# A change to a kernel

A Trainium2 kernel in raw Bass. Each change is traced through the code before it is run; then its result is given, and at the end why.

## The inputs

From the reference program:

~~~python
kernel_name = 'mk_conv_preact_d2_conv_nchw256_r4_3fde74'
~~~

The reference program's inputs, by name, type and shape:

~~~text
x: float32 [32, 64, 56, 56]
L0_conv_w1: float32 [32, 32, 3, 3]
L0_conv_w2: float32 [32, 32, 3, 3]
L0_conv_g1: float32 [32]
L0_conv_b1: float32 [32]
L0_conv_g2: float32 [64]
L0_conv_b2: float32 [64]
L0_conv_g3: float32 [32]
L0_conv_b3: float32 [32]
L1_conv_dw_w: float32 [64, 1, 3, 3]
L1_conv_dw_b: float32 [64]
L1_conv_om_w: float32 [216, 64]
L1_conv_om_b: float32 [216]
L1_conv_vp_w: float32 [64, 64]
L1_conv_vp_b: float32 [64]
L1_conv_op_w: float32 [64, 64]
~~~

## The kernel

This version passes the check below. Parts that the changes do not touch are left out, as marked.

~~~python
from contextlib import ExitStack
import numpy as np
import concourse.bass as bass
from concourse import mybir
f32 = mybir.dt.float32
i32 = mybir.dt.int32
bf16 = mybir.dt.bfloat16
ALU = mybir.AluOpType
ACT = mybir.ActivationFunctionType
AX = mybir.AxisListType
H = W = 56
HW = H * W
C = 64
CO = 32
S = 2
HH = H // 2
HALF = HH * W
TAPS = 9
# ... lines 19 to 21 left out
CN = CR * W
# ... lines 23 to 27 left out
G = 8
GK = G * TAPS
OMC = 3 * GK
LANES = 128
BR = 4
NT = H // BR
TN = BR * W
PIECES = 4
PIECE = HW // PIECES
BN3 = 448
BNP = PIECE // 2
BANK = 512
XL = 64
GS = 4
# ... lines 42 to 44 left out
PC = BR * RT * 2
LINE = GS * 12 * PC + PC
SEEN = 12 * PC
QB = 36
QC = 64
VSLOT = 7
TP = 2 * W
# ... lines 52 to 55 left out
def wait(eng, sem, value):
    if not isinstance(value, int) or value > 0:
        eng.wait_ge(sem, value)
def l0_passes(nc, x, w1t, w2t, par, con, l1_d, l2_d, x3_d, ab3, pairs):
    ctx = ExitStack()
    with ctx:
        def sb(name, shape, dt=f32):
            return ctx.enter_context(nc.sbuf_tensor(name, shape, dt))
# ... lines 64 to 92 left out
        cv = [ctx.enter_context(nc.psum_tensor(f"cv{c}", [128, 512], f32)) for c in range(NCH)]
# ... lines 94 to 98 left out
        def load_x(eng, p, done):
            for h in range(2):
                for s in range(S):
                    at = 64 * h + CO * s
# ... lines 103 to 108 left out
        def rows(ap):
            return ap.rearrange("p (r w) -> p r w", w=W)
# ... lines 111 to 117 left out
        def conv_chunk(pe, layer, u, c, done):
            for k in range(TAPS):
                for j in range(PARTS):
                    for h in range(2):
                        r = HH * h + CR * c + k // 3
                        mm = pe.matmul(cv[c][64 * h:64 * h + 64, 0:CN], wb[:, layer, j, k, :],
                                       cin[:, u, r:r + CR, k % 3:k % 3 + W],
                                       start=(k == 0 and j == 0), stop=(k == TAPS - 1 and j == PARTS - 1))
            mm.then_inc(done, 1)
        def evacuate(act, u, c, conv, conv_at, done):
            act.wait_ge(conv, conv_at)
            act.activation(lt[:, u, CN * c:CN * (c + 1)], cv[c][:, 0:CN], ACT.Copy).then_inc(done, 1)
# ... lines 130 to 137 left out
        with nc.Block() as block:
            @block.sync
            def _(sp):
# ... lines 141 to 143 left out
                for t in range(2):
                    for s in range(S):
                        at, oc = 64 * t + CO * s, CO * s + 16 * t
                        sp.dma_start(wf[at:at + CO, :, oc:oc + 16], w1t[:, :, 16 * t:16 * t + 16]).then_inc(w_in, 16)
                sp.wait_ge(w_zero, 2)
                for t in range(2):
                    for s in range(S):
                        for q in range(2):
                            at = 64 * t + CO * s + 16 * q
                            oc = CO * s + 16 * q
                            sp.dma_start(wf[at:at + 16, :, oc:oc + 16],
# ... lines 155 to 182 left out
        with nc.Block() as block:
            @block.sync
            def _(sp):
# ... lines 186 to 188 left out
                def step(p, u, last):
                    if not last:
# ... lines 191 to 213 left out
            def _(dve):
# ... lines 215 to 230 left out
                def group_stats(p, u):
                    gp = ps[:, 0:4].rearrange("p (t k) -> p t k", t=2)
                    dve.wait_ge(grp_ok, p + 1)
                    dve.tensor_copy(st_c[:, bass.ts(p, 1), :, :].rearrange("p a t k -> p (a t) k"), rhs[:, :, :])
# ... lines 235 to 244 left out
                def moments(p, u):
                    dve.wait_ge(leaky_ok, p + 1)
                    for c in range(NCH):
                        dve.bn_stats(st_l[:, bass.ts(p, 1), c, :].rearrange("p a f -> p (a f)"),
# ... lines 249 to 253 left out
                    dve.tensor_copy(st_g[:, bass.ts(p, 1), :, :].rearrange("p a k t -> p (a k) t"), gs[:, u, :, :])
                    dve.wait_ge(cross_ok, p + 1)
                    dve.tensor_copy(st_x[:, bass.ts(p, 1)], cross[:, u:u + 1]).then_inc(used_ok, 1)
                    dve.wait_ge(used_ok, p + 1)
                def step(p, i, u, last):
                    if not last:
# ... lines 260 to 281 left out
            def _(act):
                def signs(p, i, u):
                    act.wait_ge(neg_ok, p + 1)
                    wait(act, signs_in[u], NS * i)
                    for t in range(2):
                        a = act.activation(sg[:, u, t, :, 1:1 + W],
                                           rows(x_of(p, t)),
                                           ACT.Sign, bias=gs[:, u, 3, t:t + 1])
                    a.then_inc(sign_ok, 1)
                def step(p, i, u, last):
                    wait(act, l1_out[u], 16 * i)
                    for c in range(NCH):
                        if c == 2 and not last:
# ... lines 295 to 303 left out
            def _(pe):
                def groups(p):
                    pe.wait_ge(rhs_ok, p + 1)
                    wait(pe, var_ok, p)
                    pe.matmul(ps[:, 0:4], avg[:, 0, :], rhs[:, :, :], start=True, stop=True).then_inc(grp_ok, 1)
                def step(p, i, u, last):
                    pe.wait_ge(signs_in[u], NS * i + NS)
                    for c in range(NCH):
                        if c == 2 and not last:
                            groups(p + 1)
                        wait(pe, evac_ok, NCH * (p - 1) + c + 1)
# ... lines 315 to 327 left out
        with nc.Block() as block:
            @block.vector
            def _(dve):
# ... lines 331 to 336 left out
                def ts(out, a, s1, s2, op0, op1=ALU.bypass):
                    then(dve.tensor_scalar(out, a, s1, s2, op0, op1))
# ... lines 339 to 342 left out
                for t, mean, square in ((0, MA, EA), (1, MB, EB)):
# ... lines 344 to 347 left out
                    ts(vv[:, 1, :], cm, -2.0, None, ALU.mult)
# ... lines 349 to 355 left out
                    ts(c(mean), c(mean), 1.0 / pairs, None, ALU.mult)
                    ts(c(square), c(square), 1.0 / pairs, None, ALU.mult)
                tt(vv[:, 2, :], st_x[:, :], st_g[:, :, 2, 0], ALU.mult)
                then(dve.tensor_reduce(c(ELA), vv[:, 2, :], AX.X, ALU.add))
                ts(c(ELA), c(ELA), 1.0 / (pairs * HALF), None, ALU.mult)
# ... lines 361 to 384 left out
                for t, scale, shift in ((0, SCA, KA), (1, SCB, KB)):
                    gm, gr = st_g[:, :, 0, t], st_g[:, :, 2, t]
                    ts(aff[:, :, 2 * t], gr, c(scale), None, ALU.mult)
                    tt(vv[:, 0, :], aff[:, :, 2 * t], gm, ALU.mult)
                    ts(aff[:, :, 2 * t + 1], vv[:, 0, :], -1.0, c(shift), ALU.mult, ALU.add)
# ... lines 390 to 414 left out
        with nc.Block() as block:
            @block.sync
            def _(sp):
                def load_l1(p, u):
                    wait(sp, x3a_ok, p - 1)
                    sp.dma_start(lin[:, u, :], l1_d[p, :, :]).then_inc(l1_in[u], 16)
                def x3_and_signs(p, u):
                    sp.wait_ge(sign2_ok, p + 1)
                    move_signs(sp, u, signs2[u])
                    for h in range(2):
                        for s in range(S):
                            at = 64 * h + CO * s
                            sp.dma_start(
                                x3_d[S * p + s, :, h * HALF:(h + 1) * HALF].rearrange("(o t) f -> o t f", t=2),
                                xt[at:at + CO, buf(p), :, :].rearrange("p a t f -> p (a t) f")).then_inc(x3_out[u], 16)
                def step(p, u, last):
                    if not last:
                        x3_and_signs(p + 1, 1 - u)
                    sp.wait_ge(leaky2_ok, p + 1)
                    for h in range(2):
                        sp.dma_start(l2_d[bass.ts(p, 1), :, h * HALF:(h + 1) * HALF].rearrange("a q f -> (a q) f"),
# ... lines 436 to 461 left out
            def _(dve):
                def x3a(p, i, u):
                    wait(dve, sign2_ok, p - 1)
                    dve.tensor_copy(af[:, u, :], aff[:, bass.ts(p, 1), :].rearrange("p a k -> p (a k)")).then_inc(af_ok, 1)
# ... lines 466 to 469 left out
                def leaky(p, i, u):
# ... lines 471 to 474 left out
                    for c in range(NCH):
                        b = dve.bn_stats(st_l[:, bass.ts(p, 1), c, :].rearrange("p a f -> p (a f)"),
# ... lines 477 to 479 left out
                def step(p, i, u, last):
                    if not last:
# ... lines 482 to 490 left out
            def _(act):
                def x3_and_signs(p, i, u):
# ... lines 493 to 502 left out
                    wait(act, signs2[u], NS * i)
                    act.activation(sg[:, u, 1, :, 1:1 + W], rows(x_of(p, 1)), ACT.Sign)
                    settle(act)
                    act.wait_ge(x3a_ok, p + 1)
                    act.activation(sg[:, u, 0, :, 1:1 + W], rows(x_of(p, 0)),
                                   ACT.Sign).then_inc(sign2_ok, 1)
                def step(p, i, u, last):
                    wait(act, l2_out[u], NL * i)
                    for c in range(NCH):
                        if c == 1 and not last:
# ... lines 513 to 521 left out
            def _(pe):
                def step(p, i, u):
                    pe.wait_ge(signs2[u], NS * i + NS)
                    for c in range(NCH):
                        wait(pe, evac2_ok, NCH * (p - 1) + c + 1)
# ... lines 527 to 565 left out
def l1_pass(nc, x, x3_d, l2_d, ab3, flag, con3, wts3, omb, vpb, w_d, v_d, out, pairs):
    ctx = ExitStack()
    with ctx:
        def sb(name, shape, dt=f32):
            return ctx.enter_context(nc.sbuf_tensor(name, shape, dt))
        def sem(name):
            return ctx.enter_context(nc.semaphore(name))
        def pm(name, cols):
            return ctx.enter_context(nc.psum_tensor(name, [128, cols], f32))
        N = NT * pairs
        cst = sb("cst", [128, 2, 128])
        wts = sb("wts", [128, W3])
        ombt = sb("ombt", [LANES, OMC])
        vbt = sb("vbt", [LANES, 2, C])
        smat = sb("smat", [128, CT, 128])
        y = sb("y", [128, 2, HW])
        x3h = sb("x3h", [128, 2, PIECE])
        l2h = sb("l2h", [128, 2, PIECE])
        xp = sb("xp", [128, PW * PW + 8])
        omin = sb("omin", [128, 2, BR, XL])
        dwt = sb("dwt", [128, 2, TAPS, TN])
# ... lines 587 to 593 stand in the diff
        vbd = sb("vbd", [128, S, 2, VSLOT, GS, G, BR * 2])
        vsb = sb("vsb", [LANES, 2, GS, G, BR * 2])
        accs = sb("accs", [128, 2, TN])
        bn3 = sb("bn3", [128, 2 * PIECES, BN_F])
        mv3 = sb("mv3", [128, 2])
        rh3 = sb("rh3", [128, 2])
        g3 = sb("g3", [128, 4])
        eps = sb("eps3", [128, 2])
        spare = sb("spare3", [128, 1])
        minus1 = sb("minus1", [LANES, 1])
# ... lines 604 to 611 stand in the diff
        dww = wts[:, OMC + 3 * C:OMC + 3 * C + TAPS]
        dwb = wts[:, OMC + 3 * C + TAPS:W3]
        con_in, cleared3, band_clear, shifts, lines_in = map(sem, ("con3_in", "cleared3", "band_clear", "shifts", "lines_in"))
        with nc.Block() as block:
# ... lines 616 to 628 left out
            def _(dve):
# ... lines 630 to 633 left out
                for e in range(CT):
                    c = 2 - e
                    lo, hi = max(0, c), min(W, W + c)
# ... lines 637 to 656 left out
        om_ready, om_ok, abs_ok, hat_ok, mh_ok, pr_ok, mg1_ok, mg_ok = map(sem, (
            "om_ready", "om_ok", "abs_ok", "hat_ok", "mh_ok", "pr_ok", "mg1_ok", "mg_ok"))
        win_ok, wst_ok, amat_ok, accs_ok, misc_ready, misc_ok, carried, passed = map(sem, (
            "win_ok", "wst_ok", "amat_ok", "accs_ok", "misc_ready", "misc_ok", "carried", "passed"))
        act_passed = sem("act_passed")
        w_out, a_in, v_out = ([sem(f"{n}{u}") for u in range(2)] for n in ("w_out", "a_in", "v_out"))
        vb_in = [sem(f"vb_in{u}") for u in range(VSLOT)]
        out_ok = [sem(f"out_ok{k}") for k in range(PIECES)]
        ENDS = [(PIECE * (k + 1) - 1) // TN for k in range(PIECES)]
        LOAD_AT = (0, 1, 2, 4)
        SUM_AT = (1, 2, 3, 5)
        STATS_AT, GROUPS_AT, NORM_AT = 7, 8, 9
        STORE_AT = {7: (0, 0), 10: (0, 1), 0: (1, 2), 3: (1, 3)}
        def near(i, j, n, first, last):
            if (last and j + n >= NT) or (first and j + n < 0):
                return None
            return i + (j + n) // NT, (j + n) % NT
        def turn(i, j, per=2):
            return NT // per * i + j // per
        def phase(i, j):
            return NT * i + j + 5
        with nc.Block() as block:
            @block.sync
            def _(sp):
                def load_piece(q, k):
                    at = slice(PIECE * k, PIECE * (k + 1))
                    wait(sp, y_ok, PIECES * q + k - 1)
                    sp.sem_inc(passed)
                    wait(sp, out_ok[k], 16 * S * (q - 1))
                    sp.sem_inc(passed)
                    for s in range(S):
                        sp.dma_start(y[64 * s:64 * s + 64, bass.ts(q % 2, 1), at].rearrange("p a f -> p (a f)"),
                                     x[S * q + s, :, at]).then_inc(xl_in[k % 2], 16)
                        sp.dma_start(x3h[64 * s:64 * s + 64, k % 2, :], x3_d[S * q + s, :, at]).then_inc(xl_in[k % 2], 16)
                        sp.dma_start(l2h[64 * s:64 * s + CO, k % 2, :],
                                     l2_d[bass.ts(q, 1), CO * s:CO * (s + 1), at].rearrange("a c f -> (a c) f")).then_inc(xl_in[k % 2], 16)
                def store_piece(q, k):
                    at = slice(PIECE * k, PIECE * (k + 1))
                    sp.wait_ge(misc_ok, phase(q, ENDS[k] + 3) + 1)
                    sp.sem_inc(passed)
                    for s in range(S):
                        sp.dma_start(out[S * q + s, :, at],
                                     y[64 * s:64 * s + 64, bass.ts(q % 2, 1), at].rearrange("p a f -> p (a f)")).then_inc(out_ok[k], 16)
                def read_weights(i, j):
                    u = j % 2
                    sp.wait_ge(w_out[u], 16 * (turn(i, j) + 1))
                    sp.sem_inc(passed)
                    wait(sp, amat_ok, NT * i + j - 1)
                    lines = w_d[u, :]
                    for b in range(W // 8):
                        qb, m = b // 4, b % 4
                        seen = bass.AP(lines.tensor, lines.offset + 8 * b * LINE, [[SEEN, 32], [XL * LINE, S], [1, SEEN]])
                        at = (QB * qb + 8 * m) * PC
                        sp.dma_start(abuf[32 * m:32 * m + 32, u, :, at:at + SEEN], seen).then_inc(a_in[u], 16)
                def write_values(i, j):
                    u = j % 2
                    sp.wait_ge(misc_ok, NT * i + j + 2)
                    sp.sem_inc(passed)
                    wait(sp, vb_in[(j - 2) % VSLOT], 4 * 16 * (2 * i + (j - 2) // VSLOT + 1))
                    sp.dma_start(v_d[u, :].rearrange("(l z) -> l z", l=LANES), vsb[:, u, :, :, :].rearrange("l g c z -> l (g c z)")).then_inc(v_out[u], 16)
                def read_values(i, j):
# ... lines 718 to 720 left out
                    wait(sp, amat_ok, NT * i + j - VSLOT + 2)
                    rows = v_d[u, :]
                    for g in range(GS):
                        src = bass.AP(rows.tensor, rows.offset + BR * 2 * G * g, [[BR * C, 32], [32 * BR * C, 2 * S], [1, BR * 2 * G]])
                        to = vbd[g:g + 125:4, :, :, j % VSLOT, g, :, :].rearrange("p s b c z -> p (s b) (c z)")
                        sp.dma_start(to, src).then_inc(vb_in[j % VSLOT], 16)
                def step(i, j, first, last):
                    n = near(i, j, 2, first, last)
                    if n:
                        read_values(*n)
                    n = near(i, j, 3, first, last)
                    if n:
                        write_values(*n)
                    if not last and j in LOAD_AT:
                        load_piece(i + 1, LOAD_AT.index(j))
                    read_weights(i, j)
                    if j in STORE_AT:
                        back, k = STORE_AT[j]
                        if not (first and back):
                            store_piece(i - back, k)
                for k in range(PIECES):
# ... lines 742 to 746 left out
                for j in range(NT):
                    step(0, j, True, False)
                with sp.Fori(1, pairs - 1) as i:
                    for j in range(NT):
                        step(i, j, False, False)
                for j in range(NT):
                    step(pairs - 1, j, False, True)
                for k in range(2, PIECES):
                    store_piece(pairs - 1, k)
                for k in range(PIECES):
                    sp.wait_ge(out_ok[k], 16 * S * pairs)
            @block.vector
            def _(dve):
                def sum_piece(q, k):
                    at = slice(PIECE * k, PIECE * (k + 1))
                    yk = y[:, bass.ts(q % 2, 1), at].rearrange("p a f -> p (a f)")
                    dve.wait_ge(xl_in[k % 2], 6 * 16 * (PIECES // 2 * q + k // 2 + 1))
                    dve.scalar_tensor_tensor(out=yk, in0=yk, scalar=ab3[:, 1:2], in1=x3h[:, k % 2, :],
                                             op0=ALU.add, op1=ALU.add).then_inc(b3_ok, 1)
                    dve.wait_ge(b3_ok, PIECES * q + k + 1)
                    dve.scalar_tensor_tensor(out=yk, in0=l2h[:, k % 2, :], scalar=ab3[:, 0:1], in1=yk,
                                             op0=ALU.mult, op1=ALU.add).then_inc(y_ok, 1)
                    dve.wait_ge(y_ok, PIECES * q + k + 1)
                    dve.tensor_copy(spare[:, :], cst[:, 0, 0:1])
                    for c in range(2):
                        part = slice(PIECE * k + BNP * c, PIECE * k + BNP * (c + 1))
                        dve.bn_stats(bn3[:, 2 * k + c, :], y[:, bass.ts(q % 2, 1), part].rearrange("p a f -> p (a f)")).then_inc(bn3_ok, 1)
                def channel_stats(q):
                    dve.wait_ge(bn3_ok, 2 * PIECES * (q + 1))
# ... lines 776 to 782 left out
                def group_stats(q):
                    dve.tensor_scalar(g3[:, 0:1], misc[:, 480:481], -1.0, None, ALU.mult).then_inc(neg3_ok, 1)
                    dve.wait_ge(neg3_ok, q + 1)
                    dve.tensor_tensor(g3[:, 1:2], misc[:, 480:481], g3[:, 0:1], ALU.mult).then_inc(sq4_ok, 1)
                    dve.wait_ge(sq4_ok, q + 1)
                    dve.tensor_tensor(g3[:, 1:2], g3[:, 1:2], misc[:, 481:482], ALU.add).then_inc(vr3_ok, 1)
                    return dve.tensor_copy(spare[:, :], cst[:, 0, 0:1])
                def copy_values(i, j):
# ... lines 791 to 799 stand in the diff
                    dve.wait_ge(om_ready, NT * i + j + 1)
                    dve.tensor_tensor(
                        oms[:, j % 2, :, :].rearrange("q w (k g) -> q w k g", g=G),
                        om_p[:, :].rearrange("q (k z) -> q k z", k=BR)[:, :, 0:OMC].rearrange("q k (w g) -> q w k g", g=G),
                        ombt[:, :].rearrange("q (w g) -> q w g", g=G).unsqueeze(2).broadcast_to([LANES, 3 * TAPS, BR, G]),
                        ALU.add).then_inc(om_ok, 1)
                def mask_hats(i, j):
                    wait(dve, pr_ok, 3 * (NT * i + j))
                    dve.wait_ge(hat_ok, NT * i + j + 1)
                    dve.tensor_tensor(mh[:, :, :, :],
                                      oms[:, j % 2, 2 * TAPS:3 * TAPS, :].unsqueeze(1).broadcast_to([LANES, 3, TAPS, BR * G]),
                                      ht[:, j % 2, :, 0:TAPS, :], ALU.mult).then_inc(mh_ok, 1)
                def products(i, j):
# ... lines 813 to 826 stand in the diff
                        ins = group_stats(group)
                    if output:
                        ins = add_output(*output)
                    if value:
                        ins = copy_values(*value)
                    ins.then_inc(misc_ok, 1)
                def step(i, j, first, last):
                    n = near(i, j, 2, first, last)
                    if n:
                        copy_om(*n)
                    n = near(i, j, 1, first, last)
                    if n:
                        mask_hats(*n)
                        products(*n)
                    read_misc(phase(i, j), i + 1 if j == GROUPS_AT and not last else None,
                              near(i, j, 4, first, last), near(i, j, -3, first, last))
                    if not last:
                        if j in SUM_AT:
                            sum_piece(i + 1, SUM_AT.index(j))
                        if j == STATS_AT:
                            channel_stats(i + 1)
                for k in range(PIECES):
                    sum_piece(0, k)
                channel_stats(0)
                read_misc(0, group=0)
                for j in range(4):
                    read_misc(j + 1, value=(0, j))
# ... lines 854 to 857 left out
                for j in range(NT):
                    step(0, j, True, False)
                with dve.Fori(1, pairs - 1) as i:
                    for j in range(NT):
                        step(i, j, False, False)
                for j in range(NT):
                    step(pairs - 1, j, False, True)
                for j in range(3):
                    read_misc(N + j + 5, output=(pairs - 1, NT + j - 3))
            @block.gpsimd
            def _(pool):
                def deviation(q):
                    pool.wait_ge(vr3_ok, q + 1)
                    wait(pool, xp_ok, q)
                    pool.tensor_tensor(g3[:, 2:3], g3[:, 1:2], eps[:, 0:1], ALU.add).then_inc(ep3_ok, 1)
                    pool.wait_ge(ep3_ok, q + 1)
# ... lines 874 to 876 left out
                def depthwise(i, j):
# ... lines 878 to 881 left out
                    pool.tensor_tensor(d[:, 0:2, :], d[:, 0:2, :], d[:, 2:4, :], ALU.add).then_inc(dw2_ok, 1)
                    pool.wait_ge(dw2_ok, n + 1)
                    pool.tensor_tensor(d[:, 0, :], d[:, 0, :], d[:, 1, :], ALU.add).then_inc(dw3_ok, 1)
                    wait(pool, om_ready, n - 1)
# ... lines 886 to 912 stand in the diff
                    for j in range(NT):
                        step(i, j, False, False)
                for j in range(NT):
                    step(pairs - 1, j, False, True)
            @block.scalar
            def _(act):
                def normalise(q):
                    act.wait_ge(nb3_ok, q + 1)
                    wait(act, misc_ready, phase(q, 0) - 4)
                    act.activation(image[:, 1:1 + H, 1:1 + W],
                                   y[:, bass.ts(q % 2, 1), :].rearrange("p a (r w) -> p (a r) w", w=W),
                                   ACT.Identity, scale=g3[:, 2:3], bias=g3[:, 3:4]).then_inc(xp_ok, 1)
                def taps(i, j):
                    wait(act, dw_ok, NT * i + j - 1)
                    act.wait_ge(xp_ok, i + 1)
                    for k in range(TAPS):
                        r = BR * j + k // 3
                        ins = act.activation(dwt[:, j % 2, k, :].rearrange("p (r w) -> p r w", w=W),
                                             image[:, r:r + BR, k % 3:k % 3 + W],
                                             ACT.Identity, scale=dww[:, k:k + 1], bias=dwb if k == TAPS - 1 else 0.0)
                    ins.then_inc(tap_ok, 1)
                def hats(i, j):
                    t, u = NT * i + j, j % 2
                    off = oms[:, u, 0:2 * TAPS, :]
                    wait(act, pr_ok, 3 * (t - 1))
# ... lines 938 to 941 left out
                    act.activation(hj[:, :, :], ht[:, u, 1, :, :], ACT.Relu, bias=minus1[:, :], accum_out=far[:, bass.ts(t, 1)])
                    act.activation(ht[:, u, 1, :, :], ht[:, u, 1, :, :], ACT.Identity, scale=-1.0, bias=1.0)
                    act.activation(ht[:, u, 0, :, :], off, ACT.Relu, scale=-1.0).then_inc(hat_ok, 1)
                def copy_weights(i, j):
                    u = j % 2
                    wait(act, w_out[u], 16 * turn(i, j))
                    act.wait_ge(win_ok, NT * i + j + 1)
                    for h, cells in ((0, 3), (1, 2)):
                        n = cells * BR * RT
                        ins = act.activation(
                            wst[:, u, :, 120 * h:120 * h + 2 * n].rearrange("p g (m b) -> p m g b", b=2),
                            win_p[:, BANK * h:BANK * h + 8 * n].rearrange("p (m b g) -> p m g b", b=2, g=GS), ACT.Copy)
                    ins.then_inc(wst_ok, 1)
                def write_weights(i, j):
                    u = j % 2
                    act.wait_ge(wst_ok, NT * i + j + 1)
                    act.sem_inc(act_passed)
                    wait(act, a_in[u], 7 * 16 * turn(i, j))
                    lines = w_d[u, :].rearrange("(l z) -> l z", z=LINE)[:, 0:GS * SEEN].rearrange("l (g q) -> l g q", q=SEEN)
                    act.dma_start(lines[:, :, 0:BAND], wst[:, u, :, :]).then_inc(w_out[u], 16)
                def copy_acc(i, j):
# ... lines 963 to 969 stand in the diff
                        copy_acc(*n)
                    n = near(i, j, 2, first, last)
                    if n:
                        hats(*n)
                    copy_weights(i, j)
                    write_weights(i, j)
                    if not last and j == NORM_AT:
                        normalise(i + 1)
                    n = near(i, j, 5, first, last)
                    if n:
                        taps(*n)
# ... lines 981 to 985 left out
                for j in range(NT):
                    step(0, j, True, False)
                with act.Fori(1, pairs - 1) as i:
                    for j in range(NT):
                        step(i, j, False, False)
                for j in range(NT):
                    step(pairs - 1, j, False, True)
                for j in range(3):
                    copy_acc(pairs - 1, NT + j - 3)
            @block.tensor
            def _(pe):
                def groups(q):
                    pe.wait_ge(rh3_ok, q + 1)
                    return pe.matmul(misc[:, 480:482], cst[:, 0, :], rh3[:, :], start=True, stop=True)
                def values(i, j):
                    pe.wait_ge(xp_ok, i + 1)
# ... lines 1002 to 1008 stand in the diff
                def project(i, j):
# ... lines 1010 to 1016 stand in the diff
                def write_misc(p, group=None, value=None, output=None):
                    wait(pe, misc_ok, p)
                    if output:
                        mm = project(*output)
                    if value:
                        mm = values(*value)
                    if group is not None:
                        mm = groups(group)
                    mm.then_inc(misc_ready, 1)
                def offsets(i, j):
                    t = NT * i + j
                    pe.wait_ge(dw_ok, t + 1)
                    wait(pe, om_ok, t)
                    pe.sem_inc(carried)
                    for k, s in ((0, 0), (2, 1), (1, 0), (3, 1), (2, 0), (0, 1), (3, 0), (1, 1)):
                        mm = pe.matmul(om_p[64 * s:64 * s + 64, 256 * k:256 * k + OMC], omin[64 * s:64 * s + 64, j % 2, k, :],
                                       omw[64 * s:64 * s + 64, :], start=True, stop=True)
                    mm.then_inc(om_ready, 1)
                def windows(i, j):
                    t = NT * i + j
                    wait(pe, wst_ok, t)
                    pe.wait_ge(mg_ok, t + 1)
                    for e in range(CT):
                        terms = [(a, b) for a in range(3) for b in range(3) if 2 - (a + b - 2) == e]
                        to = BANK * (e // 3) + 160 * (e % 3)
                        for n, (a, b) in enumerate(terms):
                            mm = pe.matmul(win_p[:, to:to + 160], smat[:, e, :],
                                           pr[:, j % 2, 0:RT, a, b, :].rearrange("p r (k g) -> p k r g", g=G),
                                           start=n == 0, stop=n == len(terms) - 1)
                    mm.then_inc(win_ok, 1)
                def apply(i, j):
                    u, y0 = j % 2, BR * j
                    pe.wait_ge(a_in[u], 7 * 16 * (turn(i, j) + 1))
                    for b in ((0, 1) if j == 0 else (j + 1,) if j + 1 < NT else ()):
                        pe.wait_ge(vb_in[b % VSLOT], 4 * 16 * (2 * i + b // VSLOT + 1))
                    wait(pe, accs_ok, NT * i + j - 1)
                    rows = range(max(0, y0 - 2), min(H, y0 + BR + 2))
                    for yq in rows:
                        k0, k1 = max(0, yq - y0 - 2), min(BR - 1, yq - y0 + 2)
                        n = k1 - k0 + 1
                        for qb, K, x0, x1 in ((0, 128, 0, 34), (1, 96, 30, W)):
                            for s in range(S):
                                for b in range(2):
                                    seen = abuf[0:K, u, s, :]
# ... lines 1061 to 1067 stand in the diff
                    mm.then_inc(amat_ok, 1)
                def step(i, j, first, last):
                    n = near(i, j, -2, first, last)
                    if n:
                        apply(*n)
                    windows(i, j)
                    n = near(i, j, 3, first, last)
                    if n:
                        offsets(*n)
                    write_misc(phase(i, j), i + 1 if j == GROUPS_AT and not last else None,
                               near(i, j, 4, first, last), near(i, j, -3, first, last))
                write_misc(0, group=0)
                for j in range(4):
                    write_misc(j + 1, value=(0, j))
                for j in range(3):
                    offsets(0, j)
                for j in range(NT):
                    step(0, j, True, False)
                with pe.Fori(1, pairs - 1) as i:
                    for j in range(NT):
                        step(i, j, False, False)
                for j in range(NT):
                    step(pairs - 1, j, False, True)
                for j in range(3):
                    if j < 2:
                        apply(pairs - 1, NT + j - 2)
                    write_misc(N + j + 5, output=(pairs - 1, NT + j - 3))
        flag_far(nc, far, flag, misc)
def flag_far(nc, far, flag, total_p):
    with ExitStack() as ctx:
        total = ctx.enter_context(nc.sbuf_tensor("far_total", [LANES, 2], f32))
        summed, joined, flagged = (ctx.enter_context(nc.semaphore(n)) for n in ("far_summed", "far_joined", "far_flagged"))
        with nc.Block() as block:
            @block.vector
            def _(dve):
# ... lines 1103 to 1111 left out
def general_pass(nc, x, x3_d, l2_d, ab3, flag, con3, wts3, omb, vpb, places, vpad, out, samples):
    with ExitStack() as ctx:
        def sb(name, shape, dt=f32):
            return ctx.enter_context(nc.sbuf_tensor(name, shape, dt))
# ... lines 1116 to 1122 left out
        zero = sb("g_zero", [VP, VP * C // G])
# ... lines 1124 to 1148 left out
        got = sb("g_got", [TP, 4, GK, C // G])
        acc = sb("g_acc", [TP, C])
        acct = sb("g_acct", [C, TP])
        ps = [ctx.enter_context(nc.psum_tensor(f"g_ps{k}", [128, BANK], f32)) for k in range(4)]
# ... lines 1153 to 1156 left out
        dww = wts[0:C, OMC + 3 * C:OMC + 3 * C + TAPS]
        dwb = wts[0:C, OMC + 3 * C + TAPS:W3]
# ... lines 1159 to 1172 left out
        with nc.Block() as block:
            @block.sync
            def _(sp):
                for to, fr in ((cst[:, :, :], con3), (wts[:, :], wts3), (ombt[:, :], omb[0:TP, :]),
                               (vbt[:, :], vpb[0:TP, :])):
                    sp.dma_start(to, fr).then_inc(con_in, 16)
                sp.dma_start(plc[:, :, :], places).then_inc(out_ok, 16)
                sp.wait_ge(zeroed, 1)
                for g in range(G):
# ... lines 1182 to 1185 left out
                sp.wait_ge(padded, G * 16)
# ... lines 1187 to 1194 left out
        PRE = 2 + 4 + 3 + TAPS
        TILE = 15
        with nc.Block() as block:
            @block.sync
            def _(sp):
                far = sp.value_load(flag[0:1, 0:1], min_val=0, max_val=1)
                with sp.If(far > 0):
                    with sp.Fori(0, samples) as n:
                        one = bass.ts(n, 1)
# ... lines 1204 to 1208 left out
                        with sp.Fori(0, TILES) as t:
                            sp.wait_ge(vs_ok, TILES * n + t + 1)
                            for r in range(2):
                                sp.dma_start(
                                    vpad.rearrange("(g r w) c -> r w g c", g=G, r=VP)[bass.ds(2 * t + r + 2, 1), 2:2 + W, :, :].rearrange("a w g c -> (a w) g c"),
                                    vs[W * r:W * (r + 1), :].rearrange("p (g c) -> p g c", g=G)).then_inc(v_in, 16)
# ... lines 1215 to 1219 left out
            def _(dve):
                def x1_and_norm(n):
# ... lines 1222 to 1240 left out
                    image = y[:, :].rearrange("p (r w) -> p r w", w=W)
                    then(dve.tensor_scalar(xp[:, 1:1 + H, 1:1 + W], image, gst[:, 2:3], gst[:, 3:4], ALU.mult, ALU.add))
                    conv = omin[:, :].rearrange("p (r w) -> p r w", w=W)
                    then(dve.tensor_scalar(conv, xp[:, 0:H, 0:W], dww[:, 0:1], dwb, ALU.mult, ALU.add))
                    for k in range(1, TAPS):
                        then(dve.scalar_tensor_tensor(out=conv, in0=xp[:, k // 3:k // 3 + H, k % 3:k % 3 + W],
# ... lines 1247 to 1250 left out
                def values(T, t):
                    dve.tensor_scalar(stage[:, 0, :].rearrange("p (r w) -> p r w", w=W), xp[:, bass.ds(2 * t + 1, 2), 1:1 + W],
# ... lines 1253 to 1257 left out
                def tile(T, t):
                    then, used = chain(dve, tile_ok, TILE * T)
                    tt, ts = dve.tensor_tensor, dve.tensor_scalar
                    ts(stage[:, 1, :].rearrange("p (a f) -> p a f", a=1),
                       omin[:, :].rearrange("p (a f) -> p a f", f=TP)[:, bass.ts(t, 1), :], 1.0, None, ALU.mult).then_inc(ost_ok, 1)
# ... lines 1263 to 1265 left out
                    then(ts(pos[:, :, :], pos[:, :, :], -2.0, float(H + 1), ALU.max, ALU.min))
                    ts(base[:, 0, :], base[:, 0, :], 2.0, None, ALU.add)
# ... lines 1268 to 1272 left out
                    ts(rest[:, :, :], frac[:, :, :], -1.0, 1.0, ALU.mult, ALU.add)
                    then(ts(low[:, :, :], low[:, :, :], -2.0, float(H + 1), ALU.max, ALU.min))
                    tt(mk[:, 0, :], oms[:, 2 * GK:OMC], rest[:, 0, :], ALU.mult)
                    tt(mk[:, 1, :], oms[:, 2 * GK:OMC], frac[:, 0, :], ALU.mult)
                    then(ts(place[:, 0, :], low[:, 0, :], float(VP), None, ALU.mult))
# ... lines 1278 to 1282 left out
                    for c, at in ((1, 1), (2, VP), (3, VP + 1)):
                        ins = ts(place[:, c, :], place[:, 0, :], float(at), None, ALU.add)
# ... lines 1285 to 1287 left out
                    then(tt(got[:, :, :, :], got[:, :, :, :], wt[:, :, :].unsqueeze(3).broadcast_to([TP, 4, GK, C // G]), ALU.mult))
                    dve.tensor_reduce(acc[:, :], got[:, :, :, :].rearrange("p a (k g) c -> p (g c) (a k)", g=G), AX.X,
# ... lines 1290 to 1293 left out
                    yt = y[:, :].rearrange("p (a f) -> p a f", f=TP)[:, bass.ts(t, 1), :]
                    then(tt(yt, yt, st_p[0:C, 0:TP].rearrange("p (a f) -> p a f", a=1), ALU.add))
# ... lines 1296 to 1307 left out
            def _(pool):
                far = pool.value_load(flag[0:1, 0:1], min_val=0, max_val=1)
                with pool.If(far > 0):
                    with pool.Fori(0, samples) as n:
# ... lines 1312 to 1318 left out
                        with pool.Fori(0, TILES) as t:
                            pool.wait_ge(idx_ok, TILES * n + t + 1)
                            pool.sem_inc(carrier)
                            for k in range(GK):
                                for c in range(4):
                                    pool.indirect_dma_start(out=got[:, c, k, :], out_offset=None, in_=vpad,
                                                            in_offset=bass.IndirectOffsetOnAxis(ap=idx[:, c, k:k + 1], axis=0)).then_inc(got_in, 16)
# ... lines 1326 to 1348 left out
def program(nc, x, w1t, w2t, par, con, con3, wts3, omb, vpb, places, out):
    samples = x.shape[0]
    pairs = samples // S
# ... lines 1352 to 1354 left out
    w_d = nc.dram_tensor("weight_scratch", [2, LANES * LINE], f32).ap()
    v_d = nc.dram_tensor("rows_scratch", [2, LANES * BR * C], f32).ap()
    vpad = nc.dram_tensor("value_scratch", [G * VP * VP, C // G], f32).ap()
# ... lines 1358 to 1362 left out
def kernel(x, L0_conv_w1, L0_conv_w2, L0_conv_g1, L0_conv_b1, L0_conv_g2, L0_conv_b2, L0_conv_g3, L0_conv_b3,
# ... lines 1364 to 1367 left out
    at = np.arange(128)
    par = np.zeros((128, 8), np.float32)
    for col, v in ((G1, L0_conv_g1), (B1, L0_conv_b1), (G2A, L0_conv_g2[:CO]), (G2B, L0_conv_g2[CO:]),
                   (B2A, L0_conv_b2[:CO]), (B2B, L0_conv_b2[CO:]), (G3, L0_conv_g3), (B3, L0_conv_b3)):
        par[:, col] = v[at % CO]
    h, s, o = at // 64, at // CO % S, at % CO
# ... lines 1374 to 1376 left out
    con[:, 2] = (h[:, None] == 0) & (at // 64 == s[:, None]) & (at % 64 == o[:, None])
    om = L1_conv_om_w.reshape(G, 3 * TAPS, C)
    om_b = L1_conv_om_b.reshape(G, 3 * TAPS)
    yx = om[:, :2 * TAPS].reshape(G, TAPS, 2, C).transpose(2, 1, 0, 3).reshape(2 * GK, C)
    yx_b = om_b[:, :2 * TAPS].reshape(G, TAPS, 2).transpose(2, 1, 0).reshape(2 * GK)
    om = np.concatenate([yx, om[:, 2 * TAPS:].transpose(1, 0, 2).reshape(GK, C)], 0)
    om_b = np.concatenate([yx_b, om_b[:, 2 * TAPS:].T.reshape(GK)])
    wts3 = np.zeros((128, W3), np.float32)
    for s in range(S):
        r = slice(C * s, C * (s + 1))
# ... lines 1387 to 1389 left out
        wts3[r, OMC + 3 * C:OMC + 3 * C + TAPS] = L1_conv_dw_w.reshape(C, TAPS)
        wts3[r, W3 - 1] = L1_conv_dw_b
    con3 = np.zeros((128, 2, 128), np.float32)
    con3[:, 0, :] = 0.5 * (at[:, None] // 2 == at[None, :] // 2)
    con3[:, 1, :] = np.eye(128)
    lane, tap, group = np.arange(TP)[:, None], np.arange(GK) // G, np.arange(GK) % G
    places = np.zeros((TP, 3, GK), np.float32)
    places[:, 0] = lane // W + tap // 3 - 1
    places[:, 1] = lane % W + tap % 3 - 1
    places[:, 2] = group * VP * VP + 2 * VP + 2
    arrays = dict(
        x=x.reshape(samples, C, HW),
        w1t=L0_conv_w1.transpose(1, 2, 3, 0).reshape(CO, TAPS, CO),
        w2t=L0_conv_w2.transpose(1, 2, 3, 0).reshape(CO // 2, 2, TAPS, CO).transpose(1, 0, 2, 3),
        par=par, con=con, con3=con3, wts3=wts3,
        omb=np.tile(om_b[None], (LANES, 1)), vpb=np.tile(L1_conv_vp_b[None], (LANES, 1)), places=places)
# ... lines 1406 to 1414 left out
~~~

## The check

Each version is built for the chip and then run in the instruction-level simulator with its race detector on. The run must end, and the outputs must be finite and agree with the reference within bounds. A version can fail by a data race, a semaphore race, a deadlock, NaN or inf, wrong values, a read of memory that it has not written, or a refusal by the build. The simulator fills memory that was never written with NaN and refuses most reads of bytes that still belong to an earlier tile. The race detector takes semaphore waits and drains, with what follows from them, as order. Queue order serves between TensorE's matmuls and transposes, except in the row-tile case below; on another engine it does not order a compute instruction's write after an earlier compute instruction's read, whatever the distance. It also counts as data races, when nothing orders them, two engines on one PSUM bank and 32-partition quadrant, reads included; two matmuls from different row tiles of one tiling mode into one bank and quadrant; and two Pool instructions in which different Q7 cores both read or both write the same 16 partitions, the cores being counted from each operand's start partition. A wait on an engine's compute instruction covers its earlier compute instructions. Most reads of SBUF or PSUM bytes last written under another tensor's name are refused, padding included.

## Change 1, to the kernel above

~~~diff
--- before.py
+++ after.py
@@ -587,7 +587,6 @@
         oms = sb("oms", [LANES, 2, 3 * TAPS, BR * G])
         ht = sb("ht", [LANES, 2, 3, 2 * TAPS, BR * G])
         hj = sb("hj", [LANES, 2 * TAPS, BR * G])
-        mh = sb("mh", [LANES, 3, TAPS, BR * G])
         pr = sb("pr", [LANES, 2, 11, 3, 3, BR * G])
         wst = sb("wst", [LANES, 2, GS, BAND])
         abuf = sb("abuf", [128, 2, S, QC * PC])
@@ -604,8 +603,10 @@
         far = sb("far", [LANES, N])
         om_p = pm("om_p", 2 * BANK)
         win_p = pm("win_p", 2 * BANK)
-        acc_p = [pm("acc_p0", BANK), pm("acc_p1", BANK)]
-        misc = pm("misc", 2 * BANK)
+        acc_p = pm("acc_p", BANK)
+        misc = pm("misc", BANK)
+        mh_p = pm("mh_p", 2 * BANK)
+        mh = mh_p[:, 0:3 * TAPS * BR * G].rearrange("p (a w z) -> p a w z", a=3, w=TAPS)
         image = xp[:, 0:PW * PW].rearrange("p (r w) -> p r w", w=PW)
         omw = wts[:, 0:OMC]
         vpw = wts[:, OMC:OMC + C]
@@ -791,9 +792,10 @@
                     u = j % 2
                     wait(dve, v_out[u], 16 * turn(i, j))
                     for h in range(2):
+                        at = TN + 2 * C * h
                         ins = dve.tensor_tensor(
                             vsb[:, u, :, :, 4 * h:4 * h + 4].rearrange("p g c a -> p a g c"),
-                            misc[:, BANK * h + 128:BANK * h + 256].rearrange("p (a g c) -> p a g c", g=GS, c=G),
+                            misc[:, at:at + 2 * C].rearrange("p (a g c) -> p a g c", g=GS, c=G),
                             vbt[:, :, :].rearrange("p k (b g c) -> p (k b) g c", g=GS, c=G), ALU.add)
                     return ins
                 def copy_om(i, j):
@@ -813,14 +815,20 @@
                     t = NT * i + j
                     wait(dve, win_ok, t - 1)
                     dve.wait_ge(mh_ok, t + 1)
+                    rows = lambda at: pr[:, j % 2, at, :, :, :].rearrange("p k e x z -> p k (e x z)")
                     for a, slots in ((1, slice(1, 4)), (0, slice(0, 11, 5)), (2, slice(8, 3, -2))):
                         dve.tensor_tensor(
                             pr[:, j % 2, slots, :, :, :].rearrange("p k e x z -> p e k (x z)"),
                             mh[:, a, :, :].rearrange("p (k x) z -> p k (x z)", k=3).unsqueeze(1).broadcast_to([LANES, 3, 3, 3 * BR * G]),
                             ht[:, j % 2, :, TAPS:2 * TAPS, :].rearrange("p e (k x) z -> p e k (x z)", k=3), ALU.mult).then_inc(pr_ok, 1)
+                    dve.wait_ge(pr_ok, 3 * t + 2)
+                    dve.tensor_tensor(rows(slice(1, 3)), rows(slice(1, 3)), rows(slice(5, 11, 5)), ALU.add).then_inc(mg1_ok, 1)
+                    dve.wait_ge(pr_ok, 3 * t + 3)
+                    dve.wait_ge(mg1_ok, t + 1)
+                    dve.tensor_tensor(rows(slice(2, 4)), rows(slice(2, 4)), rows(slice(8, 5, -2)), ALU.add).then_inc(mg_ok, 1)
                 def add_output(i, j):
-                    yt = y[:, bass.ts(i % 2, 1), TN * j:TN * (j + 1)].rearrange("p a (h f) -> p (a h) f", h=2)
-                    return dve.tensor_tensor(yt, yt, misc[:, :].rearrange("p (h z) -> p h z", h=2)[:, :, 0:TN // 2], ALU.add)
+                    yt = y[:, bass.ts(i % 2, 1), TN * j:TN * (j + 1)].rearrange("p a f -> p (a f)")
+                    return dve.tensor_tensor(yt, yt, misc[:, 0:TN], ALU.add)
                 def read_misc(p, group=None, value=None, output=None):
                     dve.wait_ge(misc_ready, p + 1)
                     if group is not None:
@@ -886,27 +894,15 @@
                     pool.wait_ge(dw3_ok, n + 1)
                     pool.tensor_tensor(omin[:, j % 2, :, 0:W], d[:, 0, :].rearrange("p (r w) -> p r w", w=W),
                                        d[:, 8, :].rearrange("p (r w) -> p r w", w=W), ALU.add).then_inc(dw_ok, 1)
-                def merge(i, j):
-                    t = NT * i + j
-                    rows = lambda at: pr[:, j % 2, at, :, :, :].rearrange("p k e x z -> p k (e x z)")
-                    pool.wait_ge(pr_ok, 3 * t + 2)
-                    pool.tensor_tensor(rows(slice(1, 3)), rows(slice(1, 3)), rows(slice(5, 11, 5)), ALU.add).then_inc(mg1_ok, 1)
-                    pool.wait_ge(pr_ok, 3 * t + 3)
-                    pool.wait_ge(mg1_ok, t + 1)
-                    pool.tensor_tensor(rows(slice(2, 4)), rows(slice(2, 4)), rows(slice(8, 5, -2)), ALU.add).then_inc(mg_ok, 1)
                 def step(i, j, first, last):
                     n = near(i, j, 4, first, last)
                     if n:
                         depthwise(*n)
-                    n = near(i, j, 1, first, last)
-                    if n:
-                        merge(*n)
                     if not last and j == GROUPS_AT:
                         deviation(i + 1)
                 deviation(0)
                 for j in range(4):
                     depthwise(0, j)
-                merge(0, 0)
                 for j in range(NT):
                     step(0, j, True, False)
                 with pool.Fori(1, pairs - 1) as i:
@@ -963,7 +959,7 @@
                     t = NT * i + j
                     wait(act, misc_ready, t + 7)
                     act.wait_ge(amat_ok, t + 1)
-                    act.activation(accs[:, j % 2, :], acc_p[j % 2][:, 0:TN], ACT.Copy).then_inc(accs_ok, 1)
+                    act.activation(accs[:, j % 2, :], acc_p[:, TN * (j % 2):TN * (j % 2 + 1)], ACT.Copy).then_inc(accs_ok, 1)
                 def step(i, j, first, last):
                     n = near(i, j, -3, first, last)
                     if n:
@@ -1002,7 +998,7 @@
                     pe.sem_inc(carried)
                     for k, s in ((0, 0), (2, 1), (2, 0), (0, 1), (1, 0), (3, 1), (3, 0), (1, 1)):
                         at = (BR * j + k + 1) * PW + 1
-                        to = BANK * (k // 2) + 128 + C * (k % 2)
+                        to = TN + C * k
                         mm = pe.matmul(misc[64 * s:64 * s + 64, to:to + C], xp[64 * s:64 * s + 64, at:at + XL],
                                        vpw[64 * s:64 * s + 64, :], start=True, stop=True)
                     return mm
@@ -1010,7 +1006,7 @@
                     pe.wait_ge(accs_ok, NT * i + j + 1)
                     pe.sem_inc(carried)
                     for h, s in ((0, 0), (1, 1), (1, 0), (0, 1)):
-                        mm = pe.matmul(misc[64 * s:64 * s + 64, BANK * h:BANK * h + TN // 2],
+                        mm = pe.matmul(misc[64 * s:64 * s + 64, TN // 2 * h:TN // 2 * (h + 1)],
                                        wts[64 * s:64 * s + 64, OMC + C * (1 + s):OMC + C * (2 + s)],
                                        accs[64 * s:64 * s + 64, j % 2, TN // 2 * h:TN // 2 * (h + 1)], start=True, stop=True)
                     return mm
@@ -1061,7 +1057,7 @@
                                     at = (QB * qb + x0 - 32 * qb + 2) * PC + k0 * 2 * RT + 2 * (yq - y0 - k0 + 2) + b
                                     mov = bass.AP(seen.tensor, seen.offset + at, [seen.ap[0], [2 * RT - 2, n], [PC, x1 - x0]])
                                     mm = pe.matmul(
-                                        acc_p[u][32 * (2 * s + b):32 * (2 * s + b) + 32, 0:TN].rearrange("p (k w) -> p k w", w=W)[:, k0:k1 + 1, x0:x1],
+                                        acc_p[32 * (2 * s + b):32 * (2 * s + b) + 32, TN * u:TN * (u + 1)].rearrange("p (k w) -> p k w", w=W)[:, k0:k1 + 1, x0:x1],
                                         vbd[0:K, s, qb, yq // BR % VSLOT, :, :, 2 * (yq % BR) + b].rearrange("p g c -> p (g c)"),
                                         mov, start=yq == rows[0] and qb == 0, stop=yq == rows[-1] and qb == 1,
                                         skip_group_check=True)
~~~

### Trace

1. Hunks in order.
- Buffers: SBUF `mh` goes. `acc_p` becomes one bank instead of two and `misc` one instead of two. New PSUM `mh_p` takes two banks, and `mh` becomes a view of it.
- `copy_values`: reads `misc` at `TN + 2*C*h`.
- `products`: gains the two merge adds on the vector engine, with `mg1_ok` and `mg_ok`.
- `add_output`: reads `misc[:, 0:TN]` in one piece.
- Pool: `merge` and its calls go, with its waits on `pr_ok` and `mg1_ok`.
- `copy_acc`: reads columns `TN*(j%2)` onward of the one bank.
- `values` and `project`: new `misc` columns.
- `apply`: writes columns `TN*u` onward of the one bank.

2. PSUM space. `om_p` 2, `win_p` 2, `acc_p` 1, `misc` 1 and `mh_p` 2 make 8 banks, exactly what a partition has. `acc_p` uses 2*224 = 448 of 512 columns. `mh` uses 3*9*32 = 864 of 1024.

3. Layout of `misc`. TN = 4*56 = 224. `project` writes 0:112 and 112:224, and `values` writes 224 + 64k for k = 0..3, ending at 480. `groups` writes 480:482. These are disjoint and inside one bank. `copy_values` reads 224:352 (k = 0, 1) and 352:480 (k = 2, 3), matching the old halves.

4. Does `start=True` in one region of `misc` spoil another? Every matmul there has both start and stop, so nothing accumulates. The Trainium skill's PSUM page says the start flag clears bits and not data, so regions already written keep their values. Row tiles s = 0 and s = 1 write partitions 0-63 and 64-127, which are different quadrants. PE writes against vector reads of the bank are held by `wait(pe, misc_ok, p)` and `dve.wait_ge(misc_ready, p + 1)`, and a wait on the last instruction covers the earlier ones.

5. `mh` in PSUM. Writer: `mask_hats`, two SBUF inputs, fp32 output. Readers: `products`, with one PSUM input (`mh`) and one SBUF input (`ht`), so at most one input is PSUM. Both are on the vector engine. Read after write is closed by `dve.wait_ge(mh_ok, t + 1)`; the next overwrite by `wait(dve, pr_ok, 3 * (NT * i + j))`, which covers all three products of the previous tile.

6. Merge on the vector engine. The products write slots 1,2,3, then 0,5,10, then 8,6,4. The first add, slots 1,2 += 5,10, waits for `pr_ok` 3t+2, so both writers are done. The second, slots 2,3 += 8,6, waits for 3t+3 and `mg1_ok` t+1. PE's `windows(t)` waits for `mg_ok` t+1, and `pr` is reused at t+2 only after `wait(dve, win_ok, t+1)`. The removed Pool waits reappear here. No engine other than the vector one must advance between products and merge, so no new cycle arises.

7. `acc_p`. Earlier, tile t used bank t%2, so PE could fill one bank while ACT emptied the other. Now both halves share one bank. `apply` writes partitions 32*(2s+b), thus all four quadrants, and `copy_acc` reads all 128 partitions. Different columns do not separate them: the PSUM page says two engines collide by bank and quadrant, and the check counts that as a data race. Is `copy_acc(t-1)` ordered against `apply(t)`?

8. Direct waits. `apply(t)` has `wait(pe, accs_ok, NT * i + j - 1)`, that is accs_ok >= t-1, so only copies 0..t-2 are done. `copy_acc(t-1)` waits for amat_ok >= t (tile t-1 applied) and misc_ready >= t+6. Neither puts it before or after `apply(t)`.

9. First trips. PE step 2 runs `apply(0)`, then `write_misc(7)`, making misc_ready 8. PE step 3 runs `apply(1)` with `wait(pe, accs_ok, 0)`, which is no wait at all. ACT step 3 runs `copy_acc(0)` once misc_ready >= 7 and amat_ok >= 1, both reached within PE step 2. The first `project` is `project(0)` in PE step 3's `write_misc`, after `apply(1)`; its accs_ok >= 1 comes too late.

10. Could another chain force ACT step 3's copy before `apply(1)`? PE before that point has, among others, these waits:
- `windows(2)` in step 2 needs wst_ok >= 2, ACT `copy_weights(1)` in step 1, and mg_ok 3, hence `hats(2)` from ACT step 0 or the prologue.
- `offsets(5)` needs dw_ok 6, hence `taps(5)` of ACT step 0, and om_ok 5, vector work of step 2.
- `apply(1)` needs a_in[1] for tile 1, whose weights leave in ACT step 1, and vb_in[2], from values far earlier.
- `write_misc(7)` needs misc_ok 7, the vector read of phase 6, with no output to project.

None reaches ACT step 3. The reverse order is not given either: `copy_acc(0)` needs only amat_ok >= 1, and `apply(1)` raises it to 2.

11. Middle trip, tile t. PE's prior step projects tile t-2 (`near(..., -3)` in step t+1), waiting accs_ok >= t-1: again only copies through t-2. `copy_acc(t-1)` sits in ACT step t+2, whereas the weights for `apply(t)` leave in ACT step t. The gap is the same on each trip, and at the last one, `apply(pairs-1, NT-1)`, in the tail.

12. Do the accumulation bits add a second fault? The start of tile t clears the bank's bits in its quadrants, but tile t-1's group ended in PE order, and its data stay for ACT. Numerically this would be harmless; only the collision remains.

13. Row tiles in `acc_p`: both K = 128 and K = 96 start at partition 0, and PE order serves. No second race there.

14. Weighing. Space, layout, `mh` and the moved merge close. The `acc_p` pair does not: ACT reading tile t-1 and PE writing tile t touch one bank and all quadrants with nothing ordering them, from tile 1 on. As the detector judges by order rather than by luck of timing, the forecast is a data race by PSUM bank conflict at `apply(1)` against `copy_acc(0)`.

Verdict before the run: it fails with a data race (chance of passing: 4 in 100).

### Result

The version failed with a data race.

~~~text
PsumBankConflict: PSUM bank conflict (core 0): Activation READ(acc_p) and the earlier PE WRITE(acc_p) both use PSUM bank 4, partitions 0-31, and nothing orders them: the earlier instruction is PE instruction #7172 and engine Activation is only synchronized with PE instructions through #7095.
Prior Instruction I-8995 :  PE Matmult out=[dt.float32@acc_p_set+422:[[512, 32], [1, 26]]] in=[dt.float32@abuf_set+6598:[[10240, 96], [40, 26]], dt.float32@vbd_set+2306:[[7168, 96], [8, 32]]] start_tensor_calc=False stop_tensor_calc=True tile_size=(128, 32) tile_position=(0, 0) 
Current Instruction I-7385 : ACT Activation wait:S[amat_ok]>=1 out=[dt.float32@accs_set:[[448, 128], [1, 224]]] in=[dt.float32@acc_p_set:[[512, 128], [1, 224]], 0, 1, 0] func=ActivationFunctionType.Copy  update:S[accs_ok]++1
~~~

## Trying a fix

Step 14 names this fault. The read of `acc_p` from column 0 waiting `amat_ok>=1` is `copy_acc(0)`; PE #7172 writes at 422 = 224 + 3*56 + 30, `apply(1)`. Synchronization reaches only #7095. `apply(t)` must wait for copy t-1; space allows no second bank.

~~~diff
--- before.py
+++ after.py
@@ -1046,5 +1046,5 @@
                     for b in ((0, 1) if j == 0 else (j + 1,) if j + 1 < NT else ()):
                         pe.wait_ge(vb_in[b % VSLOT], 4 * 16 * (2 * i + b // VSLOT + 1))
-                    wait(pe, accs_ok, NT * i + j - 1)
+                    wait(pe, accs_ok, NT * i + j)
                     rows = range(max(0, y0 - 2), min(H, y0 + BR + 2))
                     for yq in rows:
~~~

Every `apply(t)` now follows `copy_acc(t-1)`, which itself follows `apply(t-1)`. The new risk is deadlock. That copy opens ACT step t+2 and needs `misc_ready` t+6 and `amat_ok` t; ACT step t+1 needs `windows(t+1)`. PE supplies all of these by step t+1, before `apply(t)`. In the tail, `apply(N-1)` needs `copy_acc(N-2)`, whose `misc_ready` N+5 is reached. A fault hidden in left-out lines remains possible. Chance of passing: 89 in 100.

The patched version passed the check.

The run passed, so both the order and the forecast's freedom from deadlock held in the check; the patched version was not run on a chip. The patch cures the fault, since one shared bank needs each copy ordered against the next `apply`, and the patch puts the copy first. It gives up the overlap of `apply(t)` with `copy_acc(t-1)` and keeps the whole change, whose two column halves the order no longer needs. The try's "`apply(t)` must wait for copy t-1" is stricter than the rule. `copy_acc(t-1)` could instead wait for `apply(t)`, that is for `amat_ok` t+1, while the unpatched wait of `apply(t+1)` already holds it behind that copy; the last tile, with no next `apply`, would keep its wait, and the two column halves would then be needed (not run).

## Why change 1 failed

The rule is the collision by bank and quadrant in the Trainium skill's PSUM page, which the check also states; disjoint columns do not help. Before the change, `acc_p[j % 2]` gave each tile parity its own bank, so a wait lagging two tiles was enough.

A chip is exposed too: by that page an overlap raises `PSUM_COLLISION` and colliding reads mostly return wrong data (not run).

The trace in hindsight. The forecast before the run of the change was right, and by the right cause; steps 7 to 9 decided it.

Step 9 has one slip: "misc_ready >= 7 and amat_ok >= 1, both reached within PE step 2". `misc_ready` reaches 7 with `write_misc(6)`, in PE step 1; only `amat_ok` is reached in step 2. The conclusion stands.

The result settles the doubt of step 10, whether some other chain orders the pair: none does. Step 10's "prologue" and "values far earlier" touch lines left out, but its ordering argument does not need them. The patched version then passed with the wait of `apply` raised by one copy.

To carry over. When two alternating PSUM halves are moved from separate banks into one, recount the writer's wait on the reader: a lag of two tiles was safe across banks, but in one bank and quadrant the previous tile's read must be ordered against the write, whatever the columns: either the write waits for the read, as here, or the read waits for the write.
